# Heads phase: moving the per-block denominator add to GpSimd and the PSUM evacuation of the products to ScalarE

A Trainium2 kernel in raw Bass, reviewed for correctness before it was run.

## The reference

~~~python
import numpy as np
import jax
import jax.numpy as jnp
def _softmax(x, axis=-1):
    return jax.nn.softmax(x, axis=axis)
def _gelu(x):
    return jax.nn.gelu(x, approximate=True)
def _silu(x):
    return jax.nn.silu(x)
def _sigmoid(x):
    return jax.nn.sigmoid(x)
def _layernorm(x, axis=-1, eps=1e-05):
    m = jnp.mean(x, axis=axis, keepdims=True)
    v = jnp.var(x, axis=axis, keepdims=True)
    return (x - m) / jnp.sqrt(v + eps)
def _scatter_add(tgt, idx, src, axis=0):
    return tgt.at[idx].add(src)
def _segment_sum(src, seg, n):
    return jax.ops.segment_sum(src, seg, n)
kernel_name = 'mk_gnn_ffn_d2_gnn_r16_7dde6c'
def setup_inputs(seed: int=0):
    np.random.seed(seed)
    _w = jnp.asarray
    def _rec_inputs():
        import jax
        import jax.numpy as jnp
        _gk = jax.random.key(seed)
        x = -0.0003713 + 1 * jax.random.normal(jax.random.fold_in(_gk, 1), (3125, 256), jnp.float32)
        _s = jax.random.randint(jax.random.fold_in(_gk, 2), (50000,), 0, 3125, jnp.int32)
        _d = jax.random.randint(jax.random.fold_in(_gk, 3), (50000,), 0, 3125, jnp.int32)
        _loop = jnp.arange(3125, dtype=jnp.int32)
        src = jnp.concatenate([_s, _d, _loop])
        dst = jnp.concatenate([_d, _s, _loop])
        _o = jnp.argsort(dst, stable=True)
        src = src[_o]
        dst = dst[_o]
        edge_attr_8 = 0.000735704 + 1.0001 * jax.random.normal(jax.random.fold_in(_gk, 12), (103125, 8), jnp.float32)
        return (x, src, dst, edge_attr_8)
    x, src, dst, edge_attr_8 = _rec_inputs()
    def _L0_gnn_setup():
        import jax, jax.numpy as jnp
        import numpy as np
        from jax.ops import segment_max, segment_sum
        N_NODES = 3125
        N_EDGES = 50000
        IN_CH = 256
        HEADS = 8
        OUT_CH = 32
        NEG_SLOPE = 0.2
        EPS = 1e-16
        key = jax.random.key(seed)
        k1, k2, k3, k4, k5 = jax.random.split(key, 5)
        x = jax.random.normal(k1, (N_NODES, IN_CH), dtype=jnp.float32)
        edge_index = jax.random.randint(k2, (2, N_EDGES), 0, N_NODES, dtype=jnp.int64)
        W = jax.random.normal(k3, (HEADS * OUT_CH, IN_CH), dtype=jnp.float32) * (1.0 / np.sqrt(IN_CH))
        a_left = jax.random.normal(k4, (HEADS, OUT_CH), dtype=jnp.float32) * (1.0 / np.sqrt(OUT_CH))
        a_right = jax.random.normal(k5, (HEADS, OUT_CH), dtype=jnp.float32) * (1.0 / np.sqrt(OUT_CH))
        return {'x': x, 'edge_index': edge_index, 'W': W, 'a_left': a_left, 'a_right': a_right}
    _L0_gnn_all = _L0_gnn_setup()
    _L0_gnn_in = {k: v for k, v in _L0_gnn_all.items() if k in ('W', 'a_left', 'a_right')}
    del _L0_gnn_all
    def _L0_ffn_setup():
        import jax, jax.numpy as jnp
        import numpy as np
        D_MODEL = 256
        N_EXPERTS = 16
        HIDDEN = 512
        SCALE = 0.02
        key = jax.random.key(seed)
        ks = jax.random.split(key, 5)
        x = jax.random.normal(ks[0], (4, 512, D_MODEL), dtype=jnp.float32)
        gate_w = jax.random.normal(ks[1], (D_MODEL, N_EXPERTS), dtype=jnp.float32) * SCALE
        gate_b = jnp.zeros((N_EXPERTS,), dtype=jnp.float32)
        w1 = jax.random.normal(ks[2], (N_EXPERTS, D_MODEL, HIDDEN), dtype=jnp.float32) * SCALE
        w2 = jax.random.normal(ks[3], (N_EXPERTS, D_MODEL, HIDDEN), dtype=jnp.float32) * SCALE
        w3 = jax.random.normal(ks[4], (N_EXPERTS, HIDDEN, D_MODEL), dtype=jnp.float32) * SCALE
        return {'x': x, 'gate_w': gate_w, 'gate_b': gate_b, 'w1': w1, 'w2': w2, 'w3': w3}
    _L0_ffn_all = _L0_ffn_setup()
    _L0_ffn_in = {k: v for k, v in _L0_ffn_all.items() if k in ('gate_w', 'gate_b', 'w1', 'w2', 'w3')}
    del _L0_ffn_all
    def _L1_gnn_setup():
        import jax, jax.numpy as jnp
        import numpy as np
        N = 1250
        E = 20000
        D_IN = 256
        D_H = 256
        D_E = 8
        NEG_SLOPE = 0.2
        def gat_conv(x, src, dst, W, a_src, a_dst, b):
            h = x @ W
            s = h @ a_src
            d = h @ a_dst
            alpha = jax.nn.leaky_relu(s[src] + d[dst], NEG_SLOPE)
            n = h.shape[0]
            m = jax.ops.segment_max(alpha, dst, num_segments=n)
            ex = jnp.exp(alpha - m[dst])
            denom = jax.ops.segment_sum(ex, dst, num_segments=n)
            w = ex / (denom[dst] + 1e-16)
            out = jax.ops.segment_sum(h[src] * w[:, None], dst, num_segments=n)
            return out + b
        key = jax.random.key(seed)
        ks = jax.random.split(key, 12)
        x = jax.random.normal(ks[0], (N, D_IN), jnp.float32)
        edge_index = jax.random.randint(ks[1], (2, E), 0, N, dtype=jnp.int32)
        edge_attr = jax.random.normal(ks[2], (E, D_E), jnp.float32)
        batch = jnp.zeros((N,), jnp.int32)
        def gat_params(k, d_in):
            k1, k2, k3 = jax.random.split(k, 3)
            W = jax.random.normal(k1, (d_in, D_H), jnp.float32) * (1.0 / np.sqrt(d_in))
            a_s = jax.random.normal(k2, (D_H,), jnp.float32) * 0.1
            a_d = jax.random.normal(k3, (D_H,), jnp.float32) * 0.1
            b = jnp.zeros((D_H,), jnp.float32)
            return (W, a_s, a_d, b)
        W1, as1, ad1, b1 = gat_params(ks[3], D_IN)
        W2, as2, ad2, b2 = gat_params(ks[4], D_H)
        W3, as3, ad3, b3 = gat_params(ks[5], D_H)
        return dict(x=x, edge_index=edge_index, edge_attr=edge_attr, batch=batch, W1=W1, as1=as1, ad1=ad1, b1=b1, W2=W2, as2=as2, ad2=ad2, b2=b2, W3=W3, as3=as3, ad3=ad3, b3=b3)
    _L1_gnn_all = _L1_gnn_setup()
    _L1_gnn_in = {k: v for k, v in _L1_gnn_all.items() if k in ('W1', 'as1', 'ad1', 'b1', 'W2', 'as2', 'ad2', 'b2', 'W3', 'as3', 'ad3', 'b3')}
    del _L1_gnn_all
    def _L1_ffn_setup():
        import jax, jax.numpy as jnp
        import numpy as np
        B, S, D = (8, 256, 256)
        H = 4 * D
        CAPACITY = 0.5
        key = jax.random.key(seed)
        ks = jax.random.split(key, 6)
        x = jax.random.normal(ks[0], (B, S, D), dtype=jnp.float32)
        attention_mask = jnp.zeros((B, 1, 1, S), dtype=jnp.float32)
        wr = jax.random.normal(ks[1], (D, 1), dtype=jnp.float32) * 0.02
        br = jnp.zeros((1,), dtype=jnp.float32)
        w1 = jax.random.normal(ks[2], (D, H), dtype=jnp.float32) * 0.02
        b1 = jnp.zeros((H,), dtype=jnp.float32)
        w2 = jax.random.normal(ks[3], (H, D), dtype=jnp.float32) * 0.02
        b2 = jnp.zeros((D,), dtype=jnp.float32)
        return {'x': x, 'attention_mask': attention_mask, 'wr': wr, 'br': br, 'w1': w1, 'b1': b1, 'w2': w2, 'b2': b2}
    _L1_ffn_all = _L1_ffn_setup()
    _L1_ffn_in = {k: v for k, v in _L1_ffn_all.items() if k in ('attention_mask', 'wr', 'br', 'w1', 'b1', 'w2', 'b2')}
    del _L1_ffn_all
    return {'x': x, 'src': src, 'dst': dst, 'edge_attr_8': edge_attr_8, 'L0_gnn_W': _L0_gnn_in['W'], 'L0_gnn_a_left': _L0_gnn_in['a_left'], 'L0_gnn_a_right': _L0_gnn_in['a_right'], 'L0_ffn_gate_w': _L0_ffn_in['gate_w'], 'L0_ffn_gate_b': _L0_ffn_in['gate_b'], 'L0_ffn_w1': _L0_ffn_in['w1'], 'L0_ffn_w2': _L0_ffn_in['w2'], 'L0_ffn_w3': _L0_ffn_in['w3'], 'L1_gnn_W1': _L1_gnn_in['W1'], 'L1_gnn_as1': _L1_gnn_in['as1'], 'L1_gnn_ad1': _L1_gnn_in['ad1'], 'L1_gnn_b1': _L1_gnn_in['b1'], 'L1_gnn_W2': _L1_gnn_in['W2'], 'L1_gnn_as2': _L1_gnn_in['as2'], 'L1_gnn_ad2': _L1_gnn_in['ad2'], 'L1_gnn_b2': _L1_gnn_in['b2'], 'L1_gnn_W3': _L1_gnn_in['W3'], 'L1_gnn_as3': _L1_gnn_in['as3'], 'L1_gnn_ad3': _L1_gnn_in['ad3'], 'L1_gnn_b3': _L1_gnn_in['b3'], 'L1_ffn_attention_mask': _L1_ffn_in['attention_mask'], 'L1_ffn_wr': _L1_ffn_in['wr'], 'L1_ffn_br': _L1_ffn_in['br'], 'L1_ffn_w1': _L1_ffn_in['w1'], 'L1_ffn_b1': _L1_ffn_in['b1'], 'L1_ffn_w2': _L1_ffn_in['w2'], 'L1_ffn_b2': _L1_ffn_in['b2']}
def reference(x, src, dst, edge_attr_8, L0_gnn_W, L0_gnn_a_left, L0_gnn_a_right, L0_ffn_gate_w, L0_ffn_gate_b, L0_ffn_w1, L0_ffn_w2, L0_ffn_w3, L1_gnn_W1, L1_gnn_as1, L1_gnn_ad1, L1_gnn_b1, L1_gnn_W2, L1_gnn_as2, L1_gnn_ad2, L1_gnn_b2, L1_gnn_W3, L1_gnn_as3, L1_gnn_ad3, L1_gnn_b3, L1_ffn_attention_mask, L1_ffn_wr, L1_ffn_br, L1_ffn_w1, L1_ffn_b1, L1_ffn_w2, L1_ffn_b2):
    import jax
    import jax.numpy as jnp
    def _L0_gnn_ref(x, edge_index, W, a_left, a_right):
        import jax, jax.numpy as jnp
        import numpy as np
        from jax.ops import segment_max, segment_sum
        N_NODES = 3125
        N_EDGES = 50000
        IN_CH = 256
        HEADS = 8
        OUT_CH = 32
        NEG_SLOPE = 0.2
        EPS = 1e-16
        N = x.shape[0]
        H, C = (HEADS, OUT_CH)
        loops = jnp.arange(N, dtype=edge_index.dtype)
        src = jnp.concatenate([edge_index[0], loops])
        dst = jnp.concatenate([edge_index[1], loops])
        Wh = (x @ W.T).reshape(N, H, C)
        e_left = jnp.einsum('nhc,hc->nh', Wh, a_left)
        e_right = jnp.einsum('nhc,hc->nh', Wh, a_right)
        e = e_left[src] + e_right[dst]
        e = jnp.where(e >= 0, e, NEG_SLOPE * e)
        e_max = segment_max(e, dst, num_segments=N)
        e_max = jnp.where(jnp.isfinite(e_max), e_max, 0.0)
        e_exp = jnp.exp(e - e_max[dst])
        denom = segment_sum(e_exp, dst, num_segments=N)
        alpha = e_exp / (denom[dst] + EPS)
        out = segment_sum(Wh[src] * alpha[:, :, None], dst, num_segments=N)
        return out.reshape(N, H * C)
    def _L0_ffn_ref(x, gate_w, gate_b, w1, w2, w3):
        import jax, jax.numpy as jnp
        import numpy as np
        D_MODEL = 256
        N_EXPERTS = 16
        HIDDEN = 512
        SCALE = 0.02
        n_experts = w1.shape[0]
        logits = jnp.einsum('bsd,de->bse', x, gate_w) + gate_b
        probs = jax.nn.softmax(logits, axis=-1)
        top_probs, top_idx = jax.lax.top_k(probs, 2)
        top_probs = top_probs / jnp.sum(top_probs, axis=-1, keepdims=True)
        dispatch = jnp.sum(jax.nn.one_hot(top_idx, n_experts, dtype=x.dtype) * top_probs[..., None], axis=-2)
        h1 = jnp.einsum('bsd,edh->bseh', x, w1)
        h2 = jnp.einsum('bsd,edh->bseh', x, w2)
        hidden = jax.nn.silu(h1) * h2
        expert_out = jnp.einsum('bseh,eho->bseo', hidden, w3)
        return jnp.einsum('bseo,bse->bso', expert_out, dispatch)
    def _L1_gnn_ref(x, edge_index, edge_attr, batch, W1, as1, ad1, b1, W2, as2, ad2, b2, W3, as3, ad3, b3):
        import jax, jax.numpy as jnp
        import numpy as np
        N = 1250
        E = 20000
        D_IN = 256
        D_H = 256
        D_E = 8
        NEG_SLOPE = 0.2
        def gat_conv(x, src, dst, W, a_src, a_dst, b):
            h = x @ W
            s = h @ a_src
            d = h @ a_dst
            alpha = jax.nn.leaky_relu(s[src] + d[dst], NEG_SLOPE)
            n = h.shape[0]
            m = jax.ops.segment_max(alpha, dst, num_segments=n)
            ex = jnp.exp(alpha - m[dst])
            denom = jax.ops.segment_sum(ex, dst, num_segments=n)
            w = ex / (denom[dst] + 1e-16)
            out = jax.ops.segment_sum(h[src] * w[:, None], dst, num_segments=n)
            return out + b
        norms = jnp.linalg.norm(x, axis=1, keepdims=True)
        norms = jnp.where(norms == 0, 1e-08, norms)
        x = x / norms
        loop = jnp.arange(N, dtype=edge_index.dtype)
        src = jnp.concatenate([edge_index[0], loop])
        dst = jnp.concatenate([edge_index[1], loop])
        x = jax.nn.gelu(gat_conv(x, src, dst, W1, as1, ad1, b1), approximate=False)
        x = jax.nn.gelu(gat_conv(x, src, dst, W2, as2, ad2, b2), approximate=False)
        x = jax.nn.gelu(gat_conv(x, src, dst, W3, as3, ad3, b3), approximate=False)
        return x
    def _L1_ffn_ref(x, attention_mask, wr, br, w1, b1, w2, b2):
        import jax, jax.numpy as jnp
        import numpy as np
        B, S, D = (8, 256, 256)
        H = 4 * D
        CAPACITY = 0.5
        b, s, d = x.shape
        weights = (jnp.einsum('bsd,do->bso', x, wr) + br)[..., 0]
        k = max(1, int(CAPACITY * s))
        kk = k - 1 if k > 1 else 1
        _, idx = jax.lax.top_k(weights, k)
        sel_idx = idx[:, :kk]
        sel = jnp.take_along_axis(x, sel_idx[:, :, None], axis=1)
        h = jax.nn.gelu(jnp.einsum('bkd,dh->bkh', sel, w1) + b1)
        y = jnp.einsum('bkh,hd->bkd', h, w2) + b2
        w_sel = jnp.take_along_axis(weights, sel_idx, axis=1)
        y = y * w_sel[..., None]
        batch_idx = jnp.arange(b)[:, None]
        processed = jnp.zeros_like(x).at[batch_idx, sel_idx].set(y)
        return processed + x
    edge_index = jnp.stack([src, dst])
    batch0 = jnp.zeros((3125,), jnp.int32)
    x = x + _L0_gnn_ref(_layernorm(x, axis=-1), edge_index, L0_gnn_W, L0_gnn_a_left, L0_gnn_a_right)
    x = x + _L0_ffn_ref(_layernorm(x, axis=-1)[None], L0_ffn_gate_w, L0_ffn_gate_b, L0_ffn_w1, L0_ffn_w2, L0_ffn_w3)[0]
    x = x + _L1_gnn_ref(_layernorm(x, axis=-1), edge_index, edge_attr_8, batch0, L1_gnn_W1, L1_gnn_as1, L1_gnn_ad1, L1_gnn_b1, L1_gnn_W2, L1_gnn_as2, L1_gnn_ad2, L1_gnn_b2, L1_gnn_W3, L1_gnn_as3, L1_gnn_ad3, L1_gnn_b3)
    x = x + _L1_ffn_ref(_layernorm(x, axis=-1)[None], L1_ffn_attention_mask, L1_ffn_wr, L1_ffn_br, L1_ffn_w1, L1_ffn_b1, L1_ffn_w2, L1_ffn_b2)[0]
    return x
_drawn_inputs = setup_inputs
def setup_inputs(seed=0):
    import zlib
    import numpy as np
    out = dict(_drawn_inputs(seed))
    spreads = {'L0_ffn_gate_b': (0.0, 0.754),
     'L1_gnn_b1': (0.0, 0.658),
     'L1_gnn_b2': (0.0, 0.302),
     'L1_gnn_b3': (0.0, 0.1),
     'L1_ffn_b1': (0.0, 0.8),
     'L1_ffn_b2': (0.0, 0.682)}
    factors = {'L0_ffn_gate_w': 3.738,
     'L0_ffn_w1': 3.483,
     'L0_ffn_w2': 3.447,
     'L0_ffn_w3': 3.437,
     'L1_gnn_W1': 8.0,
     'L1_gnn_as1': 8.0,
     'L1_gnn_ad1': 8.0,
     'L1_gnn_W2': 4.389,
     'L1_gnn_as2': 8.0,
     'L1_gnn_ad2': 8.0,
     'L1_gnn_as3': 8.0,
     'L1_gnn_ad3': 8.0,
     'L1_ffn_wr': 3.729,
     'L1_ffn_w1': 4.712,
     'L1_ffn_w2': 4.41}
    for name, (base, spread) in spreads.items():
        noise = np.random.default_rng([zlib.crc32(name.encode()), seed]).standard_normal(out[name].shape)
        drawn = base * np.exp(spread * noise) if base else spread * noise
        out[name] = jnp.asarray(drawn.astype(out[name].dtype))
    for name, factor in factors.items():
        out[name] = (out[name] * factor).astype(out[name].dtype)
    return out
~~~

## The kernel before

This version passed the check below.

Parts that the change does not touch are left out, as marked.

~~~python
import numpy as np
import concourse.bass as bass
from concourse import mybir
from contextlib import ExitStack
F32 = mybir.dt.float32
BF16 = mybir.dt.bfloat16
I32 = mybir.dt.int32
ALU = mybir.AluOpType
ACT = mybir.ActivationFunctionType
AX = mybir.AxisListType
P = 128
N = 3125
D = 256
E = 103125
HEADS, CH = 8, 32
NB = -(-N // P)
NP = NB * P
DL = 16
SA, SC = 8, 392
NS = SA * SC
assert NS >= N and DL * SA == P
WIN = NP // DL
WPB = P // DL
RUN = 40
assert WIN % RUN == 0
ET = -(-E // P)
EC = -(-ET // P)
GROUP = 6
ECOL = ET + GROUP
SLOPE = 0.2
PAD = 4000.0
BIG = 1024.0
NEG = -1.0e30
WQ, WPQ = 2, WIN // 2
HG = P // CH
PASSES = HEADS // HG
FULL = N // P
PART = 5
NPART = NB // PART
EXTRA = N - FULL * P
assert NPART * PART == NB and EXTRA > 0
def new_semaphore(nc, g, name):
    s = nc.alloc_semaphore(name)
# ... lines 44 to 62 left out
def edges_nodes_phase(nc, g, src, dst, x_in, w, a_l, a_r, hx, spare):
    with ExitStack() as ctx:
        sb = lambda n, s, d=F32: ctx.enter_context(nc.sbuf_tensor(n, s, d))
        sem = lambda n: new_semaphore(nc, g, n)
        NK = -(-ET // GROUP) - 1
# ... lines 68 to 81 left out
        psT = [ctx.enter_context(nc.psum_tensor(f"psT{i}", [P, 512], F32)) for i in range(2)]
# ... lines 83 to 88 left out
        R = D + 2 * HEADS
        NL = -(-HEADS * NB // P)
        LR = HEADS * NB // NL
# ... lines 92 to 103 left out
        A = sb("p0_A", [P, 2, 2 * HEADS])
# ... lines 105 to 107 left out
        psX = [ctx.enter_context(nc.psum_tensor(f"p0_x{i}", [P, 512], F32)) for i in range(2)]
        psH = [ctx.enter_context(nc.psum_tensor(f"p0_h{i}", [P, 512], F32)) for i in range(2)]
        psW = [ctx.enter_context(nc.psum_tensor(f"p0_w{i}", [P, 512], F32)) for i in range(2)]
# ... lines 111 to 117 left out
        def _(sp):
# ... lines 119 to 128 left out
            for i, v_ in enumerate((a_l, a_r)):
                fl = v_.rearrange("h c -> (h c)")
                for h in range(HEADS):
                    k, j = h // heads_per_half, h % heads_per_half
                    sp.dma_start(A[j * CH:(j + 1) * CH, k, i * HEADS + h:i * HEADS + h + 1],
                                 fl[h * CH:(h + 1) * CH].rearrange("(p o) -> p o", o=1)).then_inc(s_a, 16)
            sp.wait_ge(s_mm, 1)
            for k in range(2):
                for q in range(EC):
# ... lines 138 to 155 left out
        def _(pool):
            io = lambda o, pat, base, cm: nc.gpsimd.iota(o, pat, base=base, channel_multiplier=cm,
                                                         allow_small_or_imprecise_dtypes=True).then_inc(s_ci, 1)
            nc.gpsimd.memset(A[:, :, :], 0.0).then_inc(s_z, 1)
            nc.gpsimd.memset(g["ident"][:, :], 0.0).then_inc(s_ci, 1)
            pool.wait_ge(s_ci, 1)
            nc.gpsimd.affine_select(out=g["ident"][:, :], in_=g["ident"][:, :], compare_op=ALU.not_equal,
# ... lines 163 to 171 left out
            io(g["first"][:, :], [[-P, WIN]], 0, 0)
            nc.gpsimd.memset(srcT[:, ET:ECOL], PAD).then_inc(s_ci, 1)
            nc.gpsimd.memset(dstT[:, ET:ECOL], PAD).then_inc(s_ci, 1)
        @block.tensor
        def _(pe):
# ... lines 177 to 221 left out
        def _(act):
# ... lines 223 to 232 left out
            for k, o in enumerate((srcT, dstT)):
                for q in range(EC):
                    n = k * EC + q
                    r = min(P, ET - q * P)
                    act.wait_ge(s_T, n + 1)
                    nc.scalar.activation(o[:, q * P:q * P + r], psT[n % 2][:, 0:r], ACT.Copy).then_inc(s_Tc, 1)
            def root(p):
                part = slice(p * PART, (p + 1) * PART)
# ... lines 241 to 243 left out
            for k in range(2):
                act.wait_ge(s_wT, k + 1)
                nc.scalar.activation(wT[:, k, :], psW[k][:, 0:D], ACT.Copy).then_inc(s_wTc, 1)
            act.wait_ge(s_wTc, 2)
            for k in range(2):
                nc.scalar.activation(wx[:, k, 0:D], wT[:, k, :], ACT.Copy).then_inc(s_wx, 1)
            for k in range(2):
                act.wait_ge(s_wa, k + 1)
                nc.scalar.activation(wx[:, k, D + HEADS:R], psW[k][:, D:D + HEADS], ACT.Copy, scale=-1.0).then_inc(s_wx, 1)
                nc.scalar.activation(wx[:, k, D:D + HEADS], psW[k][:, D + HEADS:D + 2 * HEADS], ACT.Copy,
                                     scale=1.0 - SLOPE).then_inc(s_wx, 1)
            def copy_x(b):
# ... lines 256 to 258 left out
                nc.scalar.activation(xT[:, b % 2, :, :].rearrange("p k n -> p (k n)"), psX[b % 2][:, 0:2 * P],
                                     ACT.Copy).then_inc(s_xc, 1)
            def copy_h(b):
                act.wait_ge(s_h, b + 1)
                nc.scalar.activation(hx[:, b, :], psH[b % 2][:, 0:R], ACT.Copy).then_inc(s_hc, 1)
            for p in range(NPART):
                if p + 1 < NPART:
# ... lines 266 to 272 left out
            nc.scalar.activation(le[:, :].rearrange("p (h b) -> p h b", b=NB),
                                 hx[:, :, D + HEADS:R].rearrange("p b h -> p h b"), ACT.Copy).then_inc(s_le, 1)
            for j in range(NL):
                act.wait_ge(s_l, j + 1)
                nc.scalar.activation(lr[:, 0, j, :], psW[j % 2][0:LR, 0:P], ACT.Copy)
                nc.scalar.activation(lr[:, 1, j, :], psW[j % 2][0:LR, 0:P], ACT.Copy, scale=SLOPE).then_inc(s_lc, 1)
        @block.vector
        def _(dve):
# ... lines 281 to 306 left out
            c(nc.vector.tensor_reduce(tmm[:, 0, :], ef[:, 1], AX.X, ALU.min))
            nc.vector.tensor_reduce(tmm[:, 1, :], ef[:, 1], AX.X, ALU.max).then_inc(s_mm, 1)
            deviation(0)
            W = slice(0, WPQ)
# ... lines 311 to 371 left out
LOOP_Q = 25
LOOP_R = (L1_LOOPS // LOOP_Q, (N - L1_LOOPS) // LOOP_Q)
assert sum(LOOP_R) * LOOP_Q == N and max(LOOP_R) <= P
LOOP_STEPS = -(-L1_LOOPS // DL)
# ... lines 376 to 380 left out
def adjacency_phase(nc, g, el, mask):
    with ExitStack() as ctx:
        sb = lambda n, s, d=F32: ctx.enter_context(nc.sbuf_tensor(n, s, d))
        sem = lambda n: new_semaphore(nc, g, n)
        SS, AHEAD, ROWS, LATE, OUT = 4, 3, 10, 2, 4
# ... lines 386 to 403 left out
        ps = [ctx.enter_context(nc.psum_tensor(f"cnt{i}", [P, 512], F32)) for i in range(4)]
        pm = [ctx.enter_context(nc.psum_tensor(f"maskrow{i}", [P, 512], F32)) for i in range(OUT)]
# ... lines 406 to 413 left out
        LANDED = -(-LOOP_STEPS // ROWS)
        LOOP_AT = 120
# ... lines 416 to 465 left out
        def _(pe):
# ... lines 467 to 493 left out
            def combine(w0, j):
# ... lines 495 to 498 left out
                nc.tensor.matmul(o, identb[:, :], miss[:, j % ROWS, :], start=False, stop=True,
                                 skip_group_check=True).then_inc(s_sum, 1)
            pe.wait_ge(s_k, 6)
            blocks(pe, windows)
        @block.gpsimd
        def _(pool):
# ... lines 505 to 512 left out
            pool.wait_ge(s_lexp, 1)
            nc.gpsimd.tensor_scalar(lv[:, 2, :], lv[:, 1, :], 1.0, None, ALU.add).then_inc(s_lone, 1)
            pool.wait_ge(s_lln, 1)
            nc.gpsimd.tensor_scalar(lv[:, 3, :], lv[:, 2, :], -1.0, None, ALU.mult).then_inc(s_lneg, 1)
            pool.wait_ge(s_lneg, 1)
            pool.dma_start(diag, loop(3), allow_slow_non_contiguous=True).then_inc(s_lout, 16)
# ... lines 519 to 524 left out
        def _(act):
            act.sem_inc(s_log, 4)
            act.sem_inc(s_maskA, OUT)
            def stage(w):
# ... lines 529 to 531 left out
                nc.scalar.activation(stA[:, w % SS, :], g["codes"][:, 0, bass.ds(lo, GROUP)], ACT.Identity,
                                     bias=first[:, bass.ds(w, 1)])
                nc.scalar.activation(stC[:, w % SS, :], g["codes"][:, 1, bass.ds(lo, GROUP)], ACT.Copy).then_inc(s_st, 1)
            def copy_row(w):
                act.wait_ge(s_sum, w + 1)
                nc.scalar.activation(logc[:, w % ROWS, :], pm[w % OUT][:, 0:SC], ACT.Copy).then_inc(s_maskA, 1)
            for w in range(AHEAD):
                stage(w)
# ... lines 540 to 570 left out
DROP_Q = 15
DROP_R = (N - L1_LOOPS) // DROP_Q
assert DROP_R * DROP_Q == N - L1_LOOPS and DROP_R <= P
@phase
def node_phase(nc, g, name, xt, x_in=None, y=None, y_in=None, x_out=None, xn_out=None, xn_store=None,
               gelu=False, layernorm=True, x_tile=None, gate=None, s_kept=None):
    with ExitStack() as ctx:
        sb = lambda n, s, d=F32: ctx.enter_context(nc.sbuf_tensor(f"{name}_{n}", s, d))
        sem = lambda n: new_semaphore(nc, g, f"{name}_{n}")
        ps = [ctx.enter_context(nc.psum_tensor(f"{name}_ps{i}", [P, 512], F32)) for i in range(4)]
# ... lines 581 to 600 left out
        def _(sp):
# ... lines 602 to 604 left out
            if layernorm:
# ... lines 606 to 616 left out
                if x_out is not None:
                    sp.wait_ge(s_sum, sums)
                    store_nodes(sp, x, x_out, s_out)
                if xn_store is not None:
                    for p in range(NPART):
                        sp.wait_ge(s_n, (p + 1) * PART)
                        sp.dma_start(xn_store[p * PART * P:(p + 1) * PART * P, :].rearrange("(b p) f -> p b f", p=P),
                                     xn[:, p * PART:(p + 1) * PART, :]).then_inc(s_out, 16)
                if x_out is not None and s_kept is None:
                    sp.wait_ge(s_out, 32 + (16 * NPART if xn_store is not None else 0))
        @block.vector
        def _(dve):
            c = Chain(dve, s_c)
            def add(p):
                part = slice(p * PART, (p + 1) * PART)
                dve.wait_ge(s_in[p], 16 if p < NPART - 1 else 32)
                if y is not None:
                    if y_in is not None:
                        dve.wait_ge(s_yin[p], 16)
                    if gelu:
                        dve.wait_ge(s_gelu, p + 1)
                    nc.vector.tensor_tensor(x[:, part, :], x[:, part, :], y[:, part, :], ALU.add).then_inc(s_sum, 1)
            def stats(p):
                if sums:
                    dve.wait_ge(s_sum, (p + 1) * (sums // NPART))
                for b in range(p * PART, (p + 1) * PART):
                    c(nc.vector.bn_stats(st[:, b, :], x[:, b, :]))
# ... lines 644 to 675 left out
        def _(act):
# ... lines 677 to 680 left out
            def copies(p):
                for b in range(p * PART, (p + 1) * PART):
                    act.wait_ge(s_T, b + 1)
                    nc.scalar.activation(xt[:, :, b * P:(b + 1) * P],
                                         ps[b % 4][:, 0:2 * P].rearrange("p (k n) -> p k n", k=2), ACT.Copy).then_inc(s_xt, 1)
            if layernorm:
                for p in range(NPART):
# ... lines 688 to 694 left out
        def _(pe):
# ... lines 696 to 702 left out
            for b in range(NB):
# ... lines 704 to 712 left out
                last.then_inc(s_T, 1)
                if gate is not None and b >= 2:
                    gating(b - 2)
            if gate is not None:
                gating(NB - 2)
                gating(NB - 1)
TG = [7, 6, 6, 6]
T0 = [sum(TG[:i]) for i in range(4)]
CUT = T0[2] * P
assert sum(TG) * P >= NS > (sum(TG) - 1) * P
@phase
def heads_phase(nc, g, hx, el, mask, y_dram):
    with ExitStack() as ctx:
        sb = lambda n, s, d=F32: ctx.enter_context(nc.sbuf_tensor(f"hd_{n}", s, d))
        sem = lambda n: new_semaphore(nc, g, f"hd_{n}")
# ... lines 728 to 730 left out
        nm = sb("negmax", [P, 3])
        den = sb("den", [P, 3, HG, 2])
        rden = sb("rden", [P, 3, HG])
        spare = sb("spare", [1, 1])
        oT = sb("sumsT", [P, HG, P])
        fold = sb("fold", [P, CH])
        y = sb("y_stage", [P, 3, P])
        psT = [ctx.enter_context(nc.psum_tensor(f"hd_psT{i}", [P, 1024], F32)) for i in range(2)]
        psO = [ctx.enter_context(nc.psum_tensor(f"hd_psO{i}", [P, 512], F32)) for i in range(3)]
        psY = ctx.enter_context(nc.psum_tensor("hd_psY", [P, 512], F32))
        names = ("s_leaky", "s_nm", "s_exp", "s_turned", "s_copied", "s_products", "s_sum", "s_rden", "s_y", "s_oT", "s_yT",
                 "s_fold", "s_loop_in", "s_loop_exp", "s_loop_plus_one", "s_loop_ln", "s_loop_new", "s_loop_out", "s_loop_kept")
        s_lk, s_nm, s_ex, s_T, s_ev, s_mm, s_sum, s_rd, s_y, s_oT, s_yT, s_fold, s_lin, s_lexp, s_lone, s_lln, s_lneg, s_lout, s_lkept = (
            sem(n) for n in names)
        s_mask = [sem(f"s_mask{i}") for i in range(2)]
        s_store = [sem(f"s_store{i}") for i in range(3)]
        s_el = [sem(f"s_el{h}") for h in range(HG)]
        block = ctx.enter_context(nc.Block())
        BLOCKS = PASSES * NB
        UNITS = BLOCKS * HG
        CG = P // CH
        LOOP_UNIT = 6
        assert LOOP_UNIT + 1 < HG * (L1_LOOPS // P - 2)
        halves = (slice(0, CUT), slice(CUT, NS))
        def load_el(eng, q, h, i):
            rows = (g["el_dram"], g["el_slope_dram"])[i]
            eng.dma_start(el[:, h, i, :], rows[q * HG + h:q * HG + h + 1, 0:NS].broadcast_to([P, NS])).then_inc(s_el[h], 16)
        @block.sync
        def _(sp):
            for B in range(2, BLOCKS):
                sp.wait_ge(s_nm, (B - 1) * HG)
                b = B % NB
                if B == L1_LOOPS // P:
                    sp.wait_ge(s_lout, 16)
                sp.dma_start(mask[:, B % 2, :], g["mask_dram"][b * P:(b + 1) * P, :]).then_inc(s_mask[B % 2], 16)
                if b == 0:
                    for h in range(HG):
                        sp.wait_ge(s_lk, (B - 1) * HG + h + 1)
                        load_el(sp, B // NB, h, 0)
                        load_el(sp, B // NB, h, 1)
        @block.gpsimd
        def _(pool):
            diag = diagonal(g, L1_LOOPS, LOOP_R[1], LOOP_Q)
            loop = lambda i: lv[:, i, :].rearrange("p (q o) -> p q o", o=1)
            pool.dma_start(loop(0), diag, allow_slow_non_contiguous=True).then_inc(s_lin, 16)
            pool.wait_ge(s_lin, 16)
            pool.dma_start(g["diag_dram"][L1_LOOPS:N].rearrange("(r q) -> r q", q=LOOP_Q), lv[:, 0, :]).then_inc(s_lkept, 16)
            pool.wait_ge(s_lexp, 1)
            nc.gpsimd.tensor_scalar(lv[:, 2, :], lv[:, 1, :], 1.0, None, ALU.add).then_inc(s_lone, 1)
            pool.wait_ge(s_lln, 1)
            nc.gpsimd.tensor_scalar(lv[:, 3, :], lv[:, 2, :], -1.0, None, ALU.mult).then_inc(s_lneg, 1)
            pool.wait_ge(s_lneg, 1)
            pool.dma_start(diag, loop(3), allow_slow_non_contiguous=True).then_inc(s_lout, 16)
            pool.wait_ge(s_lkept, 16)
            for B in range(BLOCKS):
                q, b = B // NB, B % NB
                pool.wait_ge(s_y, B + 1)
                nc.gpsimd.dma_start(y_dram[b * P:(b + 1) * P, q * P:(q + 1) * P], y[:, B % 3, :]).then_inc(s_store[B % 3], 16)
            for i in range(3):
                pool.wait_ge(s_store[i], 16 * len(range(i, BLOCKS, 3)))
        @block.scalar
        def _(act):
            def exps(u, j):
                B, k = u // HG, u % HG
                if j == 0:
                    act.wait_ge(s_nm, u + 1)
                    if k == 0 and B >= 3:
                        act.wait_ge(s_y, B - 2)
                nc.scalar.activation(sc[:, u % 3, halves[j]], sc[:, u % 3, halves[j]], ACT.Exp, scale=-1.0,
                                     bias=nm[:, u % 3:u % 3 + 1], accum_out=den[:, B % 3, k, j:j + 1]).then_inc(s_ex, 1)
            def copy_out(u, gi):
                n = u * 4 + gi
                act.wait_ge(s_T, n + 1)
                if n >= 2:
                    act.wait_ge(s_mm, n - 1)
                w = TG[gi] * P
                nc.scalar.activation(pT[:, gi % 2, 0:w], psT[gi % 2][:, 0:w], ACT.Copy).then_inc(s_ev, 1)
            exps(0, 0)
            exps(0, 1)
            for u in range(UNITS):
                if u == LOOP_UNIT:
                    act.wait_ge(s_lin, 16)
                    nc.scalar.activation(lv[:, 1, :], lv[:, 0, :], ACT.Exp, scale=-1.0).then_inc(s_lexp, 1)
                if u == LOOP_UNIT + 1:
                    act.wait_ge(s_lone, 1)
                    nc.scalar.activation(lv[:, 2, :], lv[:, 2, :], ACT.Ln).then_inc(s_lln, 1)
                for gi in range(4):
                    copy_out(u, gi)
                    if gi % 2 == 1 and u + 1 < UNITS:
                        exps(u + 1, gi // 2)
        @block.vector
        def _(dve):
            nc.vector.tensor_reduce(fold[:, :], g["ident"][:, :].rearrange("p (j c) -> p c j", c=CH), AX.X,
                                    ALU.add).then_inc(s_fold, 1)
            def maxima(u):
                B, h, c = u // HG, u % HG, u % 3
                q, b = B // NB, B % NB
                if h == 0 and B >= 2:
                    dve.wait_ge(s_mask[B % 2], 16 * (B // 2))
                if b == 0 and q:
                    dve.wait_ge(s_el[h], 32 * q)
                if u >= 3:
                    dve.wait_ge(s_T, 4 * (u - 2))
                o = D + q * HG + h
                nc.vector.scalar_tensor_tensor(sc[:, c, :], el[:, h, 0, :], hx[:, b, o:o + 1], el[:, h, 1, :],
                                               ALU.subtract, ALU.min).then_inc(s_lk, 1)
                dve.wait_ge(s_lk, u + 1)
                nc.vector.memset(spare[:, :], 0.0)
                nc.vector.tensor_tensor_reduce(out=sc[:, c, :], in0=sc[:, c, :], in1=mask[:, B % 2, :],
                                               scale=1.0, scalar=3.0e38, op0=ALU.add, op1=ALU.min,
                                               accum_out=nm[:, c:c + 1]).then_inc(s_nm, 1)
            def sums(B):
                i = B % 3
                dve.wait_ge(s_ex, (B + 1) * HG * 2)
                nc.vector.tensor_tensor(rden[:, i, :], den[:, i, :, 0], den[:, i, :, 1], ALU.add).then_inc(s_sum, 1)
                dve.wait_ge(s_sum, B + 1)
                nc.vector.reciprocal(rden[:, i, :], rden[:, i, :]).then_inc(s_rd, 1)
                dve.wait_ge(s_mm, (B + 1) * HG * 4)
                nc.vector.tensor_copy(oT[:, :, :].rearrange("p h n -> p (h n)"), psO[i][:, 0:HG * P]).then_inc(s_oT, 1)
            def rows(B):
                i = B % 3
                dve.wait_ge(s_yT, B + 1)
                dve.wait_ge(s_rd, B + 1)
                if B >= 3:
                    dve.wait_ge(s_store[i], 16 * (B // 3))
                nc.vector.tensor_tensor(y[:, i, :].rearrange("p (h c) -> p h c", h=HG),
                                        psY[:, 0:P].rearrange("p (h c) -> p h c", h=HG),
                                        rden[:, i, :].rearrange("p (h o) -> p h o", o=1).broadcast_to([P, HG, CH]),
                                        ALU.mult).then_inc(s_y, 1)
            maxima(0)
            maxima(1)
            for u in range(UNITS):
                if u + 2 < UNITS:
                    maxima(u + 2)
                if u % HG == 0 and u:
                    sums(u // HG - 1)
                elif u % HG == 1 and u > HG:
                    rows(u // HG - 1)
            sums(BLOCKS - 1)
            rows(BLOCKS - 1)
        @block.tensor
        def _(pe):
            pe.wait_ge(s_fold, 1)
            def transposes(n):
                u, gi = n // 4, n % 4
                if gi % 2 == 0:
                    pe.wait_ge(s_ex, u * 2 + gi // 2 + 1)
                if n >= 2:
                    pe.wait_ge(s_ev, n - 1)
                for t in range(TG[gi]):
                    c0 = (T0[gi] + t) * P
                    r = min(P, NS - c0)
                    last = nc.tensor.transpose(psT[gi % 2][0:r, t * P:(t + 1) * P], sc[:, u % 3, c0:c0 + r], g["ident"][:, :])
                last.then_inc(s_T, 1)
            def products(n):
                u, gi = n // 4, n % 4
                B, h = u // HG, u % HG
                pe.wait_ge(s_ev, n + 1)
                if gi == 0 and h == 0 and B >= 3:
                    pe.wait_ge(s_y, B - 2)
                c0 = (B // NB * HG + h) * CH
                for t in range(TG[gi]):
                    tt = T0[gi] + t
                    r = min(P, NS - tt * P)
                    cg = tt % CG
                    last = nc.tensor.matmul(psO[B % 3][cg * CH:(cg + 1) * CH, h * P:(h + 1) * P], hx[0:r, tt, c0:c0 + CH],
                                            pT[0:r, gi % 2, t * P:(t + 1) * P], start=tt < CG, stop=tt >= sum(TG) - CG)
                last.then_inc(s_mm, 1)
            def transpose_sums(B):
                pe.wait_ge(s_oT, B + 1)
                for h in range(HG):
                    last = nc.tensor.matmul(psY[:, h * CH:(h + 1) * CH], oT[:, h, :], fold[:, :], start=True, stop=True)
                last.then_inc(s_yT, 1)
            transposes(0)
            for n in range(UNITS * 4):
                if n + 1 < UNITS * 4:
                    transposes(n + 1)
                products(n)
                if n % (4 * HG) == 3 and n > 4 * HG:
                    transpose_sums(n // (4 * HG) - 1)
            transpose_sums(BLOCKS - 1)
R1 = D + 2
LAYERS = 3
LAST_GROUPS = (5, 10, 15, 20, 23, NB)
@phase
def node_project_phase(nc, g, x_in, x, wx, hx, el, mask):
    with ExitStack() as ctx:
        sb = lambda n, s, d=F32: ctx.enter_context(nc.sbuf_tensor(f"np_{n}", s, d))
        sem = lambda n: new_semaphore(nc, g, f"np_{n}")
# ... lines 920 to 923 left out
        psX = [ctx.enter_context(nc.psum_tensor(f"np_x{i}", [P, 512], F32)) for i in range(2)]
        psH = [ctx.enter_context(nc.psum_tensor(f"np_h{i}", [P, 512], F32)) for i in range(2)]
        psE = [ctx.enter_context(nc.psum_tensor(f"np_e{i}", [P, 512], F32)) for i in range(2)]
# ... lines 927 to 932 left out
        GROUPS = (slice(0, 2 * PART), slice(2 * PART, NB))
# ... lines 934 to 1010 left out
        def _(act):
# ... lines 1012 to 1017 left out
            def copy_x(b):
# ... lines 1019 to 1021 left out
                nc.scalar.activation(xT[:, b % 2, :, :].rearrange("p k n -> p (k n)"), psX[b % 2][:, 0:2 * P],
                                     ACT.Copy).then_inc(s_xc, 1)
            def copy_el(b):
                act.wait_ge(s_e, b + 1)
                w = min(P, NS - b * P)
                e = psE[b % 2][:, 0:w]
                nc.scalar.activation(el[:, 0, b * P:b * P + w], e, ACT.Copy)
                nc.scalar.activation(el[:, 1, b * P:b * P + w], e, ACT.Copy, scale=SLOPE).then_inc(s_ec, 1)
            first, second = GROUPS
            root(first, 1)
# ... lines 1032 to 1072 left out
def layers_phase(nc, g, wx, hx, el, mask, y_last, x1, x, xt, wt, a):
    with ExitStack() as ctx:
        sb = lambda n, s, d=F32: ctx.enter_context(nc.sbuf_tensor(f"ly_{n}", s, d))
        sem = lambda n: new_semaphore(nc, g, f"ly_{n}")
# ... lines 1077 to 1087 left out
        psT = [ctx.enter_context(nc.psum_tensor(f"ly_psT{i}", [P, 1024], F32)) for i in range(2)]
        psO = [ctx.enter_context(nc.psum_tensor(f"ly_psO{i}", [P, 512], F32)) for i in range(2)]
        psX = ctx.enter_context(nc.psum_tensor("ly_psX", [P, 512], F32))
        psH = ctx.enter_context(nc.psum_tensor("ly_psH", [P, 512], F32))
# ... lines 1092 to 1110 left out
        LAG = 4
# ... lines 1112 to 1118 left out
        BLOCKS = LAYERS * NB
        EARLY = NB - 2
# ... lines 1121 to 1140 left out
        def _(dve):
# ... lines 1142 to 1176 left out
            def sums(B):
                c = B % 3
                dve.wait_ge(s_ex, 2 * B + 2)
                nc.vector.tensor_tensor(rden[:, c:c + 1], den[:, c, 0:1], den[:, c, 1:2], ALU.add).then_inc(s_sum, 1)
                dve.wait_ge(s_sum, B + 1)
                nc.vector.reciprocal(rden[:, c:c + 1], rden[:, c:c + 1]).then_inc(s_rd, 1)
                dve.wait_ge(s_rd, 2 * B + 1)
                dve.wait_ge(s_has, B + 1)
                nc.vector.tensor_tensor(rden[:, c:c + 1], rden[:, c:c + 1], has[:, c:c + 1], ALU.mult).then_inc(s_rd, 1)
            def rows(B):
                l, b, c = B // NB, B % NB, B % 3
                if B == 0:
                    dve.wait_ge(s_bias, 16 * LAYERS)
                dve.wait_ge(s_rd, 2 * B + 2)
                dve.wait_ge(s_mm, 4 * B + 4)
                if l < LAYERS - 1:
                    out = yb[:, B % 2, :]
# ... lines 1194 to 1197 left out
                nc.vector.scalar_tensor_tensor(out, psO[B % 2][:, 0:D], rden[:, c:c + 1], bb[:, l, :],
                                               ALU.mult, ALU.add).then_inc(s_y, 1)
            def copy_x(B):
                dve.wait_ge(s_xT, B + 1)
# ... lines 1202 to 1305 left out
        def _(act):
            def exps(B, j):
                c = B % 3
                if j == 0:
                    act.wait_ge(s_nm, B + 1)
                    if B >= 3:
                        act.wait_ge(s_y, B - 2)
                nc.scalar.activation(sc[:, c, halves[j]], sc[:, c, halves[j]], ACT.Exp, scale=-1.0,
                                     bias=nm[:, c:c + 1], accum_out=den[:, c, j:j + 1]).then_inc(s_ex, 1)
            def copy_out(B, gi):
                n = B * 4 + gi
                act.wait_ge(s_T, n + 1)
                if n >= 2:
                    act.wait_ge(s_mm, n - 1)
                w = TG[gi] * P
                nc.scalar.activation(pT[:, gi % 2, 0:w], psT[gi % 2][:, 0:w], ACT.Copy).then_inc(s_ev, 1)
            def gelu(B):
                act.wait_ge(s_y, B + 1)
                row = yb[:, B % 2, :] if B // NB < LAYERS - 1 else y_last[:, B % NB, :]
                nc.scalar.activation(row, row, ACT.Gelu).then_inc(s_g, 1)
# ... lines 1326 to 1347 left out
        def _(pe):
            def transposes(n):
                B, gi = n // 4, n % 4
                if gi % 2 == 0:
                    pe.wait_ge(s_ex, 2 * B + gi // 2 + 1)
                if n >= 2:
                    pe.wait_ge(s_ev, n - 1)
# ... lines 1355 to 1359 left out
            def products(n):
                B, gi = n // 4, n % 4
                pe.wait_ge(s_ev, n + 1)
                if gi == 0 and B >= 2:
                    pe.wait_ge(s_y, B - 1)
                for t in range(TG[gi]):
                    tt = T0[gi] + t
                    r = min(P, NS - tt * P)
                    last = nc.tensor.matmul(psO[B % 2][:, 0:D], pT[0:r, gi % 2, t * P:(t + 1) * P], hx[B // NB % 2][0:r, tt, 0:D],
                                            start=tt == 0, stop=tt == sum(TG) - 1)
                last.then_inc(s_mm, 1)
            def transpose_x(B):
                pe.wait_ge(s_g, B + 1)
# ... lines 1373 to 1428 left out
XE, HID = 16, 512
CT = 5
NCH = NB // CT
HALF = CT * P // 2
assert NCH * CT == NB and HALF <= 512
HB = HID // P
NT = (2 * N + XE * (P - 1)) // P
assert NT % 2 == 0
NPAIR = NT // 2
@phase
def router_phase(nc, g, ps, gb, xn_rows, s_kept, n_kept, tok, wgt, tile_e, spare, w3, wx, a):
    with ExitStack() as ctx:
        sb = lambda n, s, d=F32: ctx.enter_context(nc.sbuf_tensor(f"rt_{n}", s, d))
        sem = lambda n: new_semaphore(nc, g, f"rt_{n}")
# ... lines 1443 to 1474 left out
        psv = ctx.enter_context(nc.psum_tensor("rt_ps_inverse", [P, 512], F32))
        back = sb("slot_source", [P, 2, NT])
        empty = sb("slot_empty", [P, NT])
        dv = ctx.enter_context(nc.sbuf_tensor("rt_loops", [DROP_R, DROP_Q], F32))
# ... lines 1479 to 1482 left out
        psW = [ctx.enter_context(nc.psum_tensor(f"rt_w{i}", [P, 512], F32)) for i in range(2)]
# ... lines 1484 to 1486 left out
        psw = ctx.enter_context(nc.psum_tensor("rt_ps_within", [P, 512], F32))
        pst = ctx.enter_context(nc.psum_tensor("rt_ps_total", [P, 512], F32))
# ... lines 1489 to 1493 left out
        IOTAS = 9
# ... lines 1495 to 1515 left out
        def _(pool):
            iota = lambda out, pattern, base=0, cm=0: nc.gpsimd.iota(out, pattern, base=base, channel_multiplier=cm,
                                                                     allow_small_or_imprecise_dtypes=True).then_inc(s_io, 1)
            nc.gpsimd.memset(before[:, :], 1.0).then_inc(s_one, 1)
            iota(io[:, :, :], [[0, NB], [1, XE]])
            iota(floor[:, :, :], [[0, XE], [P, NB]])
# ... lines 1522 to 1564 left out
        def _(act):
            act.wait_ge(s_z, 1)
            nc.scalar.activation(lg[:, :, :], lg[:, :, :], ACT.Exp).then_inc(s_e, 1)
            def weights(l):
                for k in range(2):
                    act.wait_ge(s_wT, 2 * l + k + 1)
                    if l:
                        act.wait_ge(s_wa, 2 * l)
                    nc.scalar.activation(wT[:, k, :], psW[k][:, 0:D], ACT.Copy).then_inc(s_wTc, 1)
                for k in range(2):
                    act.wait_ge(s_wa, 2 * l + k + 1)
                    nc.scalar.activation(wx[l][:, k, D:D + 1], psW[k][:, D + 1:D + 2], ACT.Copy, scale=1.0 - SLOPE).then_inc(s_wx, 1)
                    nc.scalar.activation(wx[l][:, k, D + 1:R1], psW[k][:, D:D + 1], ACT.Copy, scale=-1.0).then_inc(s_wx, 1)
            for l in range(LAYERS):
                weights(l)
# ... lines 1580 to 1658 left out
def routed_nodes_phase(nc, g, x_in, y_dram, x1, xn1, tok, wgt, tile_e, w3, wx, a):
    with ExitStack() as ctx:
        tile = lambda n, s: ctx.enter_context(nc.sbuf_tensor(f"rn_{n}", s, F32))
        s_stored = new_semaphore(nc, g, "rn_s_stored")
# ... lines 1663 to 1665 left out
        logits = ctx.enter_context(nc.psum_tensor("rn_ps_logits", [P, 512], F32))
        with ExitStack() as first:
            xt = first.enter_context(nc.sbuf_tensor("xt1", [P, 2, NP], F32))
            y = first.enter_context(nc.sbuf_tensor("y1", [P, NB, D], F32))
            gw = first.enter_context(nc.sbuf_tensor("gate_w", [P, 2, XE], F32))
# ... lines 1671 to 1674 left out
def moe_phase(nc, g, tile_e, tok, wgt, xn_rows, x_rows, w3, a):
    with ExitStack() as ctx:
        sb = lambda n, s, d=F32: ctx.enter_context(nc.sbuf_tensor(f"moe_{n}", s, d))
        sem = lambda n: new_semaphore(nc, g, f"moe_{n}")
        WS = XE // 2
# ... lines 1680 to 1684 left out
        ps1 = [ctx.enter_context(nc.psum_tensor(f"moe_ps_h1_{i}", [P, 512], F32)) for i in range(2)]
        ps2 = [ctx.enter_context(nc.psum_tensor(f"moe_ps_h2_{i}", [P, 512], F32)) for i in range(2)]
        psx = ctx.enter_context(nc.psum_tensor("moe_ps_xT", [P, 512], F32))
        pso = [ctx.enter_context(nc.psum_tensor(f"moe_o{i}", [P, 512], F32)) for i in range(2)]
# ... lines 1689 to 1708 left out
        def _(pool):
# ... lines 1710 to 1719 left out
            for t in range(NT):
# ... lines 1721 to 1723 left out
                if t:
                    pool.wait_ge(s_y, t)
                    add_rows(t - 1)
            pool.wait_ge(s_y, NT)
            add_rows(NT - 1)
            pool.wait_ge(s_st, 16 * NT)
        @block.tensor
        def _(pe):
# ... lines 1732 to 1744 left out
            def outputs(t):
                e = expert(pe, t)
                pe.wait_ge(s_hid, t + 1)
                if t >= 2:
                    pe.wait_ge(s_y, t - 1)
                for m in range(HB):
                    last = nc.tensor.matmul(pso[t % 2][:, 0:D], hid[:, t % 2, m * P:(m + 1) * P],
# ... lines 1752 to 1776 left out
        def _(dve):
# ... lines 1778 to 1780 left out
            def copy_y(t):
                dve.wait_ge(s_o, t + 1)
                if t >= 2:
                    dve.wait_ge(s_st, 16 * (t - 1))
                nc.vector.tensor_scalar(y[:, t % 2, :], pso[t % 2][:, 0:D], wgt[:, t:t + 1], None, ALU.mult).then_inc(s_y, 1)
            copy_x(0)
            for t in range(NT):
# ... lines 1788 to 1795 left out
MH = 1024
MB = MH // P
KK = N // 2 - 1
assert int(0.5 * N) - 1 == KK
@phase
def mod_phase(nc, g, xt, ff, res, wt, a, out):
    with ExitStack() as ctx:
        sb = lambda n, s, d=F32: ctx.enter_context(nc.sbuf_tensor(f"mod_{n}", s, d))
        sem = lambda n: new_semaphore(nc, g, f"mod_{n}")
# ... lines 1805 to 1815 left out
        WCHUNKS = -(-NB // 4)
        tmp = sb("tmp", [P, 2, D])
        ps1 = [ctx.enter_context(nc.psum_tensor(f"mod_h{i}", [P, 512], F32)) for i in range(4)]
        pso = [ctx.enter_context(nc.psum_tensor(f"mod_o{i}", [P, 512], F32)) for i in range(2)]
        psw = [ctx.enter_context(nc.psum_tensor(f"mod_psw{i}", [P, 512], F32)) for i in range(2)]
# ... lines 1821 to 1839 left out
        def _(pool):
            nc.gpsimd.memset(low[:, :], 1.0).then_inc(s_k, 1)
            nc.gpsimd.memset(up[:, :], 1.0).then_inc(s_k, 1)
            pool.wait_ge(s_k, 2)
            nc.gpsimd.affine_select(out=low[:, :], in_=low[:, :], compare_op=ALU.is_gt, fill=0.0, base=0,
# ... lines 1845 to 1886 left out
        def _(act):
            for c in range(WCHUNKS):
                act.wait_ge(s_w, c + 1)
                cols = slice(4 * c * P, min(4 * c + 4, NB) * P)
                nc.scalar.activation(row[:, cols], psw[c % 2][:, 0:cols.stop - cols.start], ACT.Copy).then_inc(s_row, 1)
            act.wait_ge(s_in, 32)
            def hidden(c):
# ... lines 1894 to 1901 left out
            def outputs(c):
                for o in range(c * CT, (c + 1) * CT):
                    act.wait_ge(s_o, o + 1)
                    nc.scalar.activation(ff[:, o, :], pso[o % 2][:, 0:D], ACT.Copy).then_inc(s_ff, 1)
            for c in range(NCH):
                hidden(c)
# ... lines 1908 to 1946 left out
def program(nc, a, out):
    g = {"semaphores": []}
    with ExitStack() as ctx:
        sb = lambda n, s, d=F32: ctx.enter_context(nc.sbuf_tensor(n, s, d))
        dram = lambda n, s: nc.dram_tensor(n, s, F32).ap()
# ... lines 1952 to 1961 left out
        with ExitStack() as s:
            sbh = lambda n, sh: s.enter_context(nc.sbuf_tensor(n, sh, F32))
# ... lines 1964 to 1966 left out
            with ExitStack() as early:
                sbe = lambda n, sh, d=F32: early.enter_context(nc.sbuf_tensor(n, sh, d))
# ... lines 1969 to 1981 left out
        with nc.sbuf_tensor("moe_w3", [P, XE, HB, D], F32) as w3:
# ... lines 1983 to 1989 left out
        with ExitStack() as s:
            sbl = lambda n, sh: s.enter_context(nc.sbuf_tensor(n, sh, F32))
# ... lines 1992 to 1997 left out
_INS = ["x", "src", "dst", "L0_gnn_W", "L0_gnn_a_left", "L0_gnn_a_right", "L0_ffn_gate_w", "L0_ffn_gate_b", "L0_ffn_w1",
# ... lines 1999 to 2001 left out
def kernel(**inputs):
# ... lines 2003 to 2006 left out
    for name in _INS:
        a = np.ascontiguousarray(inputs[name])
        arrays[f"in_{name}"] = a
        args[name] = nc.dram_tensor(f"in_{name}", a.shape, mybir.dt.from_np(a.dtype), kind="ExternalInput").ap()
    o = nc.dram_tensor("out_0", (N, D), F32, kind="ExternalOutput").ap()
# ... lines 2012 to 2015 left out
~~~

## The change

The vector engine carries the two longest instructions of every unit in `heads_phase`, so the change takes per-block work off it. The add of the two halves of the softmax denominator goes to GpSimd as `halves_added`, one block ahead of the stores. The copy of the accumulated products from `psO` to `oT` goes to ScalarE as `copy_sums`, placed between `copy_out` calls. The vector engine keeps only the reciprocal in `sums` and the final multiply in `rows`.

~~~diff
--- before.py
+++ after.py
@@ -774,8 +774,15 @@
             loop = lambda i: lv[:, i, :].rearrange("p (q o) -> p q o", o=1)
             pool.dma_start(loop(0), diag, allow_slow_non_contiguous=True).then_inc(s_lin, 16)
             pool.wait_ge(s_lin, 16)
             pool.dma_start(g["diag_dram"][L1_LOOPS:N].rearrange("(r q) -> r q", q=LOOP_Q), lv[:, 0, :]).then_inc(s_lkept, 16)
+            def halves_added(B):
+                i = B % 3
+                pool.wait_ge(s_ex, (B + 1) * HG * 2)
+                if B >= 3:
+                    pool.wait_ge(s_y, B - 2)
+                nc.gpsimd.tensor_tensor(rden[:, i, :], den[:, i, :, 0], den[:, i, :, 1], ALU.add).then_inc(s_sum, 1)
+            halves_added(0)
             pool.wait_ge(s_lexp, 1)
             nc.gpsimd.tensor_scalar(lv[:, 2, :], lv[:, 1, :], 1.0, None, ALU.add).then_inc(s_lone, 1)
             pool.wait_ge(s_lln, 1)
             nc.gpsimd.tensor_scalar(lv[:, 3, :], lv[:, 2, :], -1.0, None, ALU.mult).then_inc(s_lneg, 1)
@@ -783,8 +790,10 @@
             pool.dma_start(diag, loop(3), allow_slow_non_contiguous=True).then_inc(s_lout, 16)
             pool.wait_ge(s_lkept, 16)
             for B in range(BLOCKS):
                 q, b = B // NB, B % NB
+                if B + 1 < BLOCKS:
+                    halves_added(B + 1)
                 pool.wait_ge(s_y, B + 1)
                 nc.gpsimd.dma_start(y_dram[b * P:(b + 1) * P, q * P:(q + 1) * P], y[:, B % 3, :]).then_inc(s_store[B % 3], 16)
             for i in range(3):
                 pool.wait_ge(s_store[i], 16 * len(range(i, BLOCKS, 3)))
@@ -804,8 +813,13 @@
                 if n >= 2:
                     act.wait_ge(s_mm, n - 1)
                 w = TG[gi] * P
                 nc.scalar.activation(pT[:, gi % 2, 0:w], psT[gi % 2][:, 0:w], ACT.Copy).then_inc(s_ev, 1)
+            def copy_sums(B):
+                act.wait_ge(s_mm, (B + 1) * HG * 4)
+                if B:
+                    act.wait_ge(s_yT, B)
+                nc.scalar.activation(oT[:, :, :].rearrange("p h n -> p (h n)"), psO[B % 3][:, 0:HG * P], ACT.Copy).then_inc(s_oT, 1)
             exps(0, 0)
             exps(0, 1)
             for u in range(UNITS):
                 if u == LOOP_UNIT:
@@ -815,10 +829,13 @@
                     act.wait_ge(s_lone, 1)
                     nc.scalar.activation(lv[:, 2, :], lv[:, 2, :], ACT.Ln).then_inc(s_lln, 1)
                 for gi in range(4):
                     copy_out(u, gi)
+                    if gi == 2 and u % HG == 0 and u:
+                        copy_sums(u // HG - 1)
                     if gi % 2 == 1 and u + 1 < UNITS:
                         exps(u + 1, gi // 2)
+            copy_sums(BLOCKS - 1)
         @block.vector
         def _(dve):
             nc.vector.tensor_reduce(fold[:, :], g["ident"][:, :].rearrange("p (j c) -> p c j", c=CH), AX.X,
                                     ALU.add).then_inc(s_fold, 1)
@@ -840,14 +857,10 @@
                                                scale=1.0, scalar=3.0e38, op0=ALU.add, op1=ALU.min,
                                                accum_out=nm[:, c:c + 1]).then_inc(s_nm, 1)
             def sums(B):
                 i = B % 3
-                dve.wait_ge(s_ex, (B + 1) * HG * 2)
-                nc.vector.tensor_tensor(rden[:, i, :], den[:, i, :, 0], den[:, i, :, 1], ALU.add).then_inc(s_sum, 1)
                 dve.wait_ge(s_sum, B + 1)
                 nc.vector.reciprocal(rden[:, i, :], rden[:, i, :]).then_inc(s_rd, 1)
-                dve.wait_ge(s_mm, (B + 1) * HG * 4)
-                nc.vector.tensor_copy(oT[:, :, :].rearrange("p h n -> p (h n)"), psO[i][:, 0:HG * P]).then_inc(s_oT, 1)
             def rows(B):
                 i = B % 3
                 dve.wait_ge(s_yT, B + 1)
                 dve.wait_ge(s_rd, B + 1)
~~~

## The check

The check is the build for the chip, then a run in the instruction-level simulator with its race detector on. The run must end, and the outputs must be finite and agree with the reference within bounds. The ways it can end:

A. it passes
B. a data race: two accesses to the same memory (SBUF, PSUM or DRAM) that nothing orders, a PSUM bank conflict among them
C. a semaphore race: a wait that different increments can meet, or an increment or clear that is not ordered with a wait and can change what the wait sees
D. deadlock or hang: instructions wait on each other for ever, whether the build finds the cycle, the simulator stops, or the run times out
E. NaN or inf turns up in an output or on the way
F. wrong values: finite, but they differ from the reference by more than the check allows
G. a read of memory that was never written or still holds another tile's data, or an access out of bounds
H. the build refuses the kernel: no space, an operand or instruction that the hardware rules do not allow, or a check of the builder such as low-precision accumulation
I. the chip stops the program with an error

## The review, before the run

The constants are HG = 4, BLOCKS = 50 and UNITS = 200. Blocks take units 4B to 4B+3.

**den and rden.** ACT writes `den`, and GpSimd now reads it after `pool.wait_ge(s_ex, (B + 1) * HG * 2)`. The next write of the slot, in block B+3, waits `s_y >= B+1`. That passes through `rows(B)`, and DVE waited on `s_sum` before it. `rden[:, i]` is rewritten by GpSimd after `pool.wait_ge(s_y, B - 2)`, so `rows(B-3)` has read it. Safe.

**s_sum.** There is one GpSimd increment per block, 50 in all, against waits up to 50. Safe.

**Progress on GpSimd.** `halves_added(0)` needs `s_ex >= 8`, which ACT reaches at u = 2, before `s_lexp` at u = 6 and the `s_lone` wait at u = 7. `halves_added(1)` comes after `s_lln`, and DVE needs it only at u = 8, after `maxima(10)`. Later, `halves_added(B+1)` needs `maxima(4B+7)`, which DVE issues before `rows(B)`. `rows(B)` needs the store of B-3, issued long before. No cycle.

**Progress on ACT.** `copy_sums(B)` at u = 4B+4 follows `copy_out(u, 2)`, whose own wait gives `s_mm >= 16B+17`, so its wait for 16B+16 is already met. `transpose_sums(B)` runs after `products(16B+19)`, which needs `copy_out(u, 3)`, issued after `copy_sums(B)`. No cycle.

**oT.** ACT overwrites it after `act.wait_ge(s_yT, B)`, so PE has read the earlier contents. PE reads it after `s_oT`. Safe.

**psO.** ACT reads bank B%3 after all 16 product groups. PE fills the two other banks meanwhile and returns to this one only after its own `s_oT` wait and `s_y`. Safe.

**psY.** This is a single bank. PE writes it in `transpose_sums(B)` and DVE reads it in `rows(B)`. PE has no explicit wait for `rows(B-1)`; its only wait is `pe.wait_ge(s_oT, B + 1)`. In the old code that was enough, because DVE raised `s_oT` in `sums(B)`, which follows `rows(B-1)` in DVE order. Now ACT raises `s_oT`, so another path has to exist.

For B from 1 to 48 there is an accidental path. At u = 4B+4 ACT runs `exps(u + 1, 0)` before `copy_sums(B)`, and so has waited for `s_nm >= 4B+6`. That is raised by `maxima(4B+5)`, issued on DVE in its trip u = 4B+3. `rows(B-1)` is in trip 4B+1, so it is covered. For B = 1, `s_nm >= 10` comes from trip 7 and `rows(0)` is in trip 5.

For B = 49 the path is gone. DVE trip 197 issues `maxima(199)` and then `rows(48)`. Trips 198 and 199 issue no maxima, so the largest `s_nm` is 200 and it precedes `rows(48)`. The trailing `copy_sums(BLOCKS - 1)` waits for `s_mm >= 800` and `s_yT >= 49`. Both come from PE, and the latter only says that `psY` was filled for block 48.

The greatest `s_y` that ACT or PE waits for is 47 (`B - 2` with B = 49), which is `rows(46)`. GpSimd does wait for `s_y >= 49`, but neither ACT nor PE waits on GpSimd after that. So PE's write of `psY` in `transpose_sums(49)` is unordered with DVE's read of `psY` in `rows(48)`.

In time the two probably lie well apart, since PE still has `exps(199)` and unit 199 to get through. Values would likely be right, but a detector that follows semaphore order has no edge here. The Trainium skill's PSUM page also requires engines on one bank and quadrant to be kept apart by semaphores.

**Legality and numerics.** The GpSimd add touches only SBUF fp32. `ACT.Copy` from PSUM to fp32 SBUF is already used in this phase. No new tile is allocated, and PSUM stays at 4 + 3 + 1 banks.

Least trusted: the trailing `copy_sums(BLOCKS - 1)` and the reuse of `psY` behind it.

A 0.14, B 0.79, C 0.02, D 0.02, E 0.005, F 0.01, G 0.005, H 0.005, I 0.005

Forecast: B.

## The result

The version failed with a data race.

~~~text
PsumBankConflict: PSUM bank conflict (core 0): PE WRITE(hd_psY) and the earlier DVE READ(hd_psY) both use PSUM bank 7, partitions 0-31, and nothing orders them: the earlier instruction is DVE instruction #2433 and engine PE is only synchronized with DVE instructions through #2432. Two engines may not access one 2048-byte PSUM bank within the same 32-partition quadrant at the same time, reads included and whether or not their bytes overlap (here partitions 0-127 on DVE and 0-127 on PE): the bank is one single-ported RAM per partition and the hardware does not arbitrate. On trn2 the NEFF runs to completion and NRT reports TRAINIUM_NC_ERROR_TYPE_PSUM_COLLISION (NRT_EXEC_COMPLETED_WITH_ERR, code 1004), a colliding read can return corrupted data and a colliding Activation or DVE write is mostly dropped; measured for every pairing of a PE write, an Activation read or write and a DVE read or write in one block, clean across quadrants and across banks. Order the two with a semaphore wait, or put them on different banks. (neuron-cc's scheduler fences such pairs, in a pass concourse does not run; Tile serializes the accesses to each PSUM bank.)
Prior Instruction I-22769 : DVE TensorTensor wait:S[hd_s_store0]>=256 out=[dt.float32@hd_y_stage_set:[[384, 128], [1, 128]]] in=[dt.float32@hd_psY_set:[[512, 128], [1, 128]], dt.float32@hd_rden_set:[[12, 128], [1, 4], [0, 32]]] op=AluOpType.mult  update:S[hd_s_y]++1
Current Instruction I-35070 :  PE Matmult wait:S[hd_s_oT]>=50 out=[dt.float32@hd_psY_set:[[512, 128], [1, 32]]] in=[dt.float32@hd_fold_set:[[32, 128], [1, 32]], dt.float32@hd_sumsT_set:[[512, 128], [1, 128]]] start_tensor_calc=True stop_tensor_calc=True tile_size=(128, 128) tile_position=(0, 0) 
~~~

## The repair

A later version passed the same check. Against the failing version:

~~~diff
--- before.py
+++ after.py
@@ -905,18 +905,20 @@
                 for t in range(TG[gi]):
                     tt = T0[gi] + t
                     r = min(P, NS - tt * P)
                     cg = tt % CG
                     last = nc.tensor.matmul(psO[B % 3][cg * CH:(cg + 1) * CH, h * P:(h + 1) * P], hx[0:r, tt, c0:c0 + CH],
                                             pT[0:r, gi % 2, t * P:(t + 1) * P], start=tt < CG, stop=tt >= sum(TG) - CG)
                 last.then_inc(s_mm, 1)
             def transpose_sums(B):
                 pe.wait_ge(s_oT, B + 1)
+                if B:
+                    pe.wait_ge(s_y, B)
                 for h in range(HG):
                     last = nc.tensor.matmul(psY[:, h * CH:(h + 1) * CH], oT[:, h, :], fold[:, :], start=True, stop=True)
                 last.then_inc(s_yT, 1)
             transposes(0)
             for n in range(UNITS * 4):
                 if n + 1 < UNITS * 4:
                     transposes(n + 1)
                 products(n)
                 if n % (4 * HG) == 3 and n > 4 * HG:
~~~

## Why

The fault is a missing order on `psY`, the single PSUM bank shared by all blocks. PE writes it in `transpose_sums(B)` and DVE reads it in `rows(B)`. Before PE writes block B, `rows(B-1)` must have finished reading.

**What ordered it before.** PE's only wait there is `pe.wait_ge(s_oT, B + 1)`. In the earlier version DVE raised `s_oT` itself, with the `tensor_copy` in `sums(B)`, and DVE issues `sums(B)` after `rows(B-1)`. The wait for the copy therefore also covered the read of `psY`.

**What the change did.** `copy_sums` now raises `s_oT` from ACT. It waits for `s_mm` and `s_yT`, both raised by PE. `s_yT` says that `psY` was filled, not that it was read. The edge from DVE to PE is gone from this path.

**Why 49 blocks go unreported.** With HG = 4 and BLOCKS = 50, `copy_sums(B)` for B up to 48 runs at u = 4B+4, after `exps(u + 1, 0)`. That call waits for `s_nm >= 4B+6`, raised by `maxima(4B+5)`, which DVE issues in trip 4B+3. `rows(B-1)` is in trip 4B+1, so it is covered by chance. Block 0 has no earlier read.

**Why block 49 fails.**
- DVE trip 197 issues `maxima(199)` and then `rows(48)`. No maxima follow, so the last `s_nm` precedes that read.
- The trailing `copy_sums(BLOCKS - 1)` waits for no DVE semaphore.
- The largest `s_y` that ACT or PE waits for is 47, which covers `rows(46)`.

**How the message fits.** The DVE instruction waits for `S[hd_s_store0]>=256`. In `rows`, 16·(B//3) = 256 with B % 3 = 0 gives B = 48. The PE instruction waits for `S[hd_s_oT]>=50`, which gives B = 49. PE is synchronized through DVE #2432 and the read is #2433, so the read is the first DVE instruction left out. That fits the `tensor_tensor_reduce` of `maxima(199)`, which directly precedes the read in DVE order, although the message does not name #2432.

**The repair.** The line that removes the fault is `pe.wait_ge(s_y, B)` in `transpose_sums`. DVE raises `s_y` once per block, on the very instruction that reads `psY`. A count of B means that `rows(0)` to `rows(B-1)` are done. For B = 49 the wait is for 49, which is `rows(48)`.

This is a real order between reader and next writer, not a silencing of the check. For earlier blocks it puts an explicit one beside the accidental path. `if B:` only skips the first fill, where there is nothing to wait for.

The new wait adds no cycle. `rows(B-1)` needs `transpose_sums(B-1)`, the reciprocal of block B-1 and an older store, and the maxima before it on DVE need PE transposes up to unit 4B; none of these needs `transpose_sums(B)`.

The repair leaves `copy_sums`, `halves_added` and their semaphores as they were, and that version passed. So the GpSimd add, `den`, `rden`, `s_sum`, `oT` and the reuse of `psO` are not part of the fault.

**Not settled.** The run does not show whether the two accesses came close in time. The checker reports the lack of order, not a measured overlap or a wrong value.

## On a chip

The Trainium skill's PSUM page says that a PE write and a VectorE access to one bank and quadrant at the same time raise a collision error, and that colliding reads mostly return wrong data; the hardware neither arbitrates nor stalls. By the code an overlap is unlikely here: `rows(48)` itself waits on PE only for `transpose_sums(48)` in unit 196, and PE still has units 197 to 199 before its next write of `psY`, but nothing guarantees it. No run on a chip is shown.

## The review in hindsight

The review forecast B and named the pair that the tool reported: `transpose_sums(49)` on PE against the `psY` read in `rows(48)` on DVE.

The deciding step was to ask what the old wait had implied besides its own buffer: "In the old code that was enough, because DVE raised `s_oT` in `sums(B)`, which follows `rows(B-1)` in DVE order." That turned a moved copy into a question about a different bank.

The second step was to follow the replacement path to the end of the loop. The path through `s_nm` holds for blocks 1 to 48, and a check of one middle block would have closed the suspicion wrongly. The review counted the last trips instead: "Trips 198 and 199 issue no maxima, so the largest `s_nm` is 200 and it precedes `rows(48)`." It then ruled out `s_y` as another route by its largest waited value, 47. The message's 256 and 50 match these counts.

Its caution that the values would likely be right is neither confirmed nor refuted by the run.

## What to carry to other kernels

When an instruction that raises a semaphore moves to another engine, list everything the old engine had done before it in program order: a waiter may have relied on any of that. For every buffer that relied on the implied order, find a new edge or add a wait on the earlier user's own semaphore, as `pe.wait_ge(s_y, B)` does. Check the last trips separately, because an order that holds by way of look-ahead work ends when the look-ahead runs out.
